# A change to a kernel

A Trainium2 kernel in Tile. Each change is traced through the code before it is run; then its result is given, and at the end why.

## The inputs

From the reference program:

~~~python
kernel_name = 'mk_vit_tower_d1_tok_img256_e98e00'
~~~

The reference program's inputs, by name, type and shape:

~~~text
x: float32 [4, 64, 512, 64]
L0_tok_W: float32 [256, 1152]
L0_attn_Wq: float32 [256, 256]
L0_attn_bq: float32 [256]
L0_attn_Wk: float32 [256, 256]
L0_attn_bk: float32 [256]
L0_attn_Wv: float32 [256, 256]
L0_attn_bv: float32 [256]
L0_attn_decay: float32 [256]
L0_attn_ln1_g: float32 [256]
L0_attn_ln1_b: float32 [256]
L0_attn_W1: float32 [1024, 256]
L0_attn_b1: float32 [1024]
L0_attn_W2: float32 [256, 1024]
L0_attn_b2: float32 [256]
L0_attn_ln2_g: float32 [256]
L0_attn_ln2_b: float32 [256]
L0_ffn_router_w: float32 [8, 256]
L0_ffn_w1: float32 [8, 256, 256]
L0_ffn_b1: float32 [8, 256]
L0_ffn_w2: float32 [8, 256, 256]
L0_ffn_b2: float32 [8, 256]
~~~

## The kernel

This version passes the check below. Parts that the changes do not touch are left out, as marked.

~~~python
from contextlib import ExitStack
from itertools import zip_longest
import numpy as np
import concourse.bass as bass
import concourse.tile as tile
from concourse import mybir
from concourse.bass import ts
from concourse.masks import make_identity
from concourse._compat import with_exitstack
F32 = mybir.dt.float32
I32 = mybir.dt.int32
U16 = mybir.dt.uint16
BF16 = mybir.dt.bfloat16
AF = mybir.ActivationFunctionType
ALU = mybir.AluOpType
AX = mybir.AxisListType
P = 128
PATCH, STRIDE = 16, 8
NF = PATCH // 2 + 1
EPS = 1e-5
TERMS = [
    list(range(0, NF, 2)) + [NF + f for f in range(2, NF - 1, 2)],
    list(range(1, NF, 2)) + [NF + f for f in range(1, NF - 1, 2)],
]
CH = len(TERMS[0]) // 2
BQ, BK, BV, DEC, G1, B1, G2, B2, MB1, EB1 = 0, 2, 4, 6, 8, 10, 12, 14, 16, 24
@with_exitstack
def vit_tower_kernel(
# ... lines 29 to 42 left out
):
    nc = tc.nc
    B, NBLK, _, XW = x.shape
    D = wtok.shape[2]
    C = P // 2
    H = w1.shape[1]
    E = rw.shape[1]
    KD, KH = D // P, H // P
    J = STRIDE // 2
    TT = 4
    G = P // TT
    BLK = TT * P
    U = TT // 2
    NV = 8
    NQ = XW // (J * NV) // TT
    S = 2 * P
    NW = wex.shape[1]
    NB = B * NBLK
    NTOK = NB * BLK
    RW = D + 4
    FIRST, DIFF, SECOND, NUMBER = D, D + 1, D + 2, D + 3
    NS = NB - 1
    PERB = 2 * BLK // S
    FULL = [max(0, PERB * n - (E - 1)) for n in range(NS)]
    FULL.append(PERB * NS + E - 1)
    REG = NTOK + S
    ROWS = E * REG
    KMAX = FULL[NS] - FULL[NS - 1]
    const = ctx.enter_context(tc.tile_pool(name="const", bufs=1))
    early = ExitStack()
    emb = early.enter_context(tc.tile_pool(name="emb", bufs=1, side="right"))
    xpool = early.enter_context(tc.tile_pool(name="xp", bufs=1, side="right"))
    p_mm = ctx.enter_context(tc.tile_pool(name="p_mm", bufs=4, space=bass.MemoryType.PSUM))
    p_tm = ctx.enter_context(tc.tile_pool(name="p_tm", bufs=3, space=bass.MemoryType.PSUM))
    p_sm = ctx.enter_context(tc.tile_pool(name="p_sm", bufs=1, space=bass.MemoryType.PSUM))
    ident = const.tile([P, P], F32)
    make_identity(nc, ident)
    def load_x(i):
        xb = xpool.tile([P, XW], F32, name="xb")
        nc.sync.dma_start(out=xb, in_=x[i // NBLK, i % NBLK])
        return xb
    wu = emb.tile([P, 5, J, D], F32)
    with tc.tile_pool(name="prep", bufs=1) as prep:
        cf = prep.tile([P, J, 2 * CH * 2], F32)
        nc.sync.dma_start(out=cf, in_=coef)
        wf = prep.tile([P, 2, CH, D], F32)
        for lo, hi in ((0, 1), (1, CH), (CH, 2 * CH)):
            to = wf.rearrange("p o k d -> p (o k) d")[:, lo:hi]
            nc.sync.dma_start(out=to, in_=wtok[:, lo:hi, :])
        xs = {0: load_x(0)}
        same = prep.tile([P, C], F32)
        nc.vector.tensor_tensor(same, ident[:, :C], ident[:, C:], ALU.add)
        shape = [P, 2 * CH * 2, C]
        mix = prep.tile([P, J, 2 * CH * 2, C], F32)
        for j in range(J):
            nc.vector.tensor_tensor(
                mix[:, j],
                cf[:, j, :].unsqueeze(2).to_broadcast(shape),
                same.unsqueeze(1).to_broadcast(shape),
                ALU.mult,
            )
        for j in range(J):
            ps = p_mm.tile([P, 2, D], F32, name="mm")
            for odd in range(2):
                for k in range(CH):
                    n = (odd * CH + k) * 2
                    nc.tensor.matmul(
                        ps[:, odd, :],
                        lhsT=mix[:, j, n : n + 2, :].rearrange("p h c -> p (h c)"),
# ... lines 112 to 120 left out
    vec = const.tile([P, vecs.shape[1]], F32)
    nc.sync.dma_start(out=vec, in_=vecs)
    wqkv_sb = const.tile([P, 3, KD, D], F32)
    nc.sync.dma_start(out=wqkv_sb, in_=wqkv.rearrange("w (k p) d -> p w k d", p=P))
    w1_sb = const.tile([P, KD, H], F32)
    nc.sync.dma_start(out=w1_sb, in_=w1.rearrange("(k p) h -> p k h", p=P))
    w2_sb = const.tile([P, KH, D], F32)
    nc.sync.dma_start(out=w2_sb, in_=w2.rearrange("(k p) d -> p k d", p=P))
    rw_sb = const.tile([P, KD, G], F32)
    nc.gpsimd.memset(rw_sb, 0.0)
    nc.sync.dma_start(out=rw_sb[:, :, :E], in_=rw.rearrange("(k p) e -> p k e", p=P))
    mb2_sb = const.tile([P, D], F32)
    nc.sync.dma_start(out=mb2_sb, in_=mb2.partition_broadcast(P))
    rc = const.tile([P, 2, P], BF16)
    with tc.tile_pool(name="marks", bufs=1) as marks:
        rc_f = marks.tile([P, 2, P], F32)
        nc.sync.dma_start(out=rc_f, in_=route_c)
        nc.gpsimd.tensor_copy(rc, rc_f)
    mhalf = const.tile([P, 2, TT], F32)
    nc.gpsimd.memset(mhalf, -0.5)
    key0 = const.tile([P, TT, E], F32)
    for e in range(E):
        nc.gpsimd.memset(key0[:, :, e : e + 1], float(E - e))
    tile_f = const.tile([P, KMAX], F32)
    nc.gpsimd.iota(tile_f, pattern=[[1, KMAX]], base=0, channel_multiplier=0, allow_small_or_imprecise_dtypes=True)
    ones_e = const.tile([P, E], F32)
    nc.gpsimd.memset(ones_e, 1.0)
    euler = const.tile([P, TT], F32)
    nc.gpsimd.memset(euler, float(np.e))
    first = const.tile([P, E + 1], F32)
    for e in range(E + 1):
        nc.gpsimd.memset(first[:, e : e + 1], float(e * REG + (S if e < E else 0)))
    ends = const.tile([P, E + 1], F32)
    cnt = ends[:, :E]
    nc.gpsimd.tensor_copy(cnt, first[:, :E])
    nc.gpsimd.memset(ends[:, E:], float(S))
    row_f = const.tile([P, 2], F32)
    nc.gpsimd.iota(row_f, pattern=[[P, 2]], base=0, channel_multiplier=1, allow_small_or_imprecise_dtypes=True)
    aside = const.tile([P, 2], F32)
    nc.gpsimd.iota(aside, pattern=[[P, 2]], base=NTOK, channel_multiplier=1, allow_small_or_imprecise_dtypes=True)
    taken = const.tile([P, E], F32)
    nc.gpsimd.memset(taken, 0.0)
    none = const.tile([P, 2, RW], F32)
    nc.gpsimd.memset(none, 0.0)
    nc.gpsimd.iota(
        none[:, :, NUMBER : NUMBER + 1].bitcast(I32), pattern=[[1, 2]], base=NTOK, channel_multiplier=2
    )
    dram = ctx.enter_context(tc.tile_pool(name="dram", bufs=1, space=bass.MemoryType.DRAM))
    one = ctx.enter_context(tc.tile_pool(name="one", bufs=1))
    two = ctx.enter_context(tc.tile_pool(name="two", bufs=2))
    three = ctx.enter_context(tc.tile_pool(name="three", bufs=3))
    four = ctx.enter_context(tc.tile_pool(name="four", bufs=4))
    six = ctx.enter_context(tc.tile_pool(name="six", bufs=6))
    five = ctx.enter_context(tc.tile_pool(name="five", bufs=5))
    twelve = ctx.enter_context(tc.tile_pool(name="twelve", bufs=12))
    small = ctx.enter_context(tc.tile_pool(name="small", bufs=2))
    def fold(w, g, b, to):
        n, M = w.shape[1], w.shape[3] // P
        room = one.tile([P, TT, 2 * D], U16, name="planes").rearrange("p t d -> p (t d)").bitcast(F32)
        turned = room[:, : n * M * G].rearrange("p (m q) -> p m q", q=G)
        columns = room[:, KH * G : (KH + KD) * G].rearrange("p (k q) -> p k q", q=G)
        nc.gpsimd.memset(columns, 0.0)
        nc.gpsimd.tensor_copy(columns[:, :, 0], vec[:, b : b + KD])
        ps = p_sm.tile([P, n * M, G], F32, name="sm")
        for i in range(n):
            for k in range(KD):
                parts = w[:, i, k, :].rearrange("p (m g q) -> p g m q", g=TT, q=G)
                for q in range(TT):
                    nc.tensor.matmul(
                        ps[ts(q, G), i * M : (i + 1) * M],
                        lhsT=columns[:, k, :],
                        rhs=parts[:, q],
                        start=k == 0,
                        stop=k == KD - 1,
                        tile_position=(0, q * G),
                    )
        nc.vector.transpose(turned.rearrange("p m q -> p (m q)"), ps.rearrange("p m q -> p (m q)"))
        nc.vector.tensor_tensor(vec[:, to : to + n * M], vec[:, to : to + n * M], turned[:, :, 0], ALU.add)
        for k in range(KD):
            nc.scalar.mul(w[:, :, k, :], w[:, :, k, :], vec[:, g + k : g + k + 1])
    class Norm:
        def __init__(self):
            self.st = small.tile([P, TT, 6], F32, name="st")
            self.mv = small.tile([P, TT, 2], F32, name="mv")
        def stats(self, src, t):
            nc.vector.bn_stats(self.st[:, t, :], src[:, t, :])
            nc.vector.bn_aggr(self.mv[:, t, :], self.st[:, t, :])
        def factors_here(self):
            self.rstd = small.tile([P, 1, TT], F32, name="rstd1")
            y, var, t = self.rstd[:, 0, :], self.mv[:, :, 1], self.st[:, :, 0]
            bits = y.bitcast(I32)
            nc.vector.tensor_scalar(var, var, EPS, None, ALU.add)
            nc.vector.tensor_scalar(bits, var.bitcast(I32), 1, None, ALU.arith_shift_right)
            nc.vector.tensor_scalar(bits, bits, -1.0, float(0x5F375A00), ALU.mult, ALU.add)
            for _ in range(3):
                nc.vector.tensor_tensor(t, y, y, ALU.mult)
                nc.vector.scalar_tensor_tensor(t, t, -0.5, var, ALU.mult, ALU.mult)
                nc.vector.scalar_tensor_tensor(y, t, 1.5, y, ALU.add, ALU.mult)
        def factors(self, twice=False):
            n = 2 if twice else 1
            self.rstd = small.tile([P, n, TT], F32, name=f"rstd{n}")
            nc.gpsimd.tensor_scalar(self.rstd[:, 0, :], self.mv[:, :, 1], EPS, None, ALU.add)
            if twice:
                nc.gpsimd.tensor_scalar(
                    self.rstd[:, 1, :], self.mv[:, :, 1], 1.0 + EPS, EPS * EPS, ALU.mult, ALU.add
                )
            nc.gpsimd.tensor_tensor(self.rstd, self.rstd, mhalf[:, 0:n, :], ALU.pow)
        def apply(self, dst, src, i=0):
            for t in range(TT):
                nc.vector.tensor_scalar(
                    dst[:, t, :D],
                    src[:, t, :],
                    self.mv[:, t, 0:1],
                    self.rstd[:, i, t : t + 1],
                    ALU.subtract,
                    ALU.mult,
                )
    def to_features(dst, src):
        for k in range(KD):
            ps = p_mm.tile([P, BLK], F32, name="mm")
            for t in range(TT):
                nc.tensor.transpose(ps[:, ts(t, P)], src[:, t, ts(k, P)], ident)
            nc.scalar.copy(dst[:, k, :], ps)
    def halves(a):
        return [a.bitcast(U16)[:, :, i : 2 * D : 2] for i in (1, 0)]
    class Turn:
        def split(self, src):
            planes = one.tile([P, TT, 2 * D], U16, name="planes")
            for i, half in enumerate(halves(src)):
                nc.scalar.copy(planes[:, :, i * D : (i + 1) * D], half)
            self.start([planes.rearrange("p t d -> p (t d)")])
        def start(self, planes):
            self.turned = one.tile([P, TT, 2, KD, P], U16, name="turned")
            n = TT // len(planes)
            for j, plane in enumerate(planes):
                to = self.turned[:, j * n : (j + 1) * n]
                nc.sync.dma_start(out=to.rearrange("p t i k q -> p (t i k) q"), in_=plane, transpose=True)
        def join(self, dst, copy):
            for k in range(KD):
                to = dst[:, k, :].bitcast(U16).rearrange("p (t q i) -> p i t q", t=TT, i=2)
                for i in range(2):
                    copy(to[:, 1 - i], self.turned[:, :, i, k, :])
    def feature_mm(w, rhs, m):
        ps = p_mm.tile([P, BLK], F32, name="mm")
        for k in range(KD):
            nc.tensor.matmul(ps, lhsT=w[:, k, ts(m, P)], rhs=rhs[:, k, :], start=k == 0, stop=k == KD - 1)
        return ps
    def rows_of(i):
        return out[ts(i, BLK), :].rearrange("(q t) d -> q t d", q=P)
    carry = const.tile([P, KD], F32)
    EARLY = 6
    class Block:
        def __init__(self, i):
            self.i = i
        def differences(self, xb):
# ... lines 276 to 281 left out
            self.xv = emb.tile([P, 5, w, NQ], F32, name="xv")
            v = [self.xv[:, i] for i in range(5)]
            def more(to, a, by, b):
                nc.vector.scalar_tensor_tensor(to, a, by, b, ALU.mult, ALU.add)
            def less(to, a, b):
                nc.vector.tensor_tensor(to, a, b, ALU.subtract)
            less(v[1], s3, s2)
            less(v[2], s2, s1)
            more(v[2], v[2], -2.0, v[1])
            more(v[1], s1, -2.0, v[1])
            yield
            less(v[3], s3, s1)
            less(v[0], s0[:, :, :NQ], s2)
            more(v[0], v[0], 2.0, v[3])
            less(v[4], s0[:, :, 1:], s2)
            more(v[4], v[3], -2.0, v[4])
            yield
        def embed(self):
            xv = self.xv.rearrange("p i (j w) n -> p i j (w n)", j=J)
            self.h = three.tile([P, TT, D], F32, name="h")
            h = [self.h[:, t, :] for t in range(TT)]
            def products(which):
                ps = p_tm.tile([P, 2, D], F32, name="tm")
                for n, i in enumerate(which):
                    for j in range(J):
                        nc.tensor.matmul(
                            ps[:, n, :], lhsT=xv[:, i, j, :], rhs=wu[:, i, j, :], start=j == 0, stop=j == J - 1
                        )
                return ps
            def scaled(to, a, by, b, op):
                nc.vector.scalar_tensor_tensor(to, a, by, b, ALU.mult, op)
            ab = emb.tile([P, 2, D], F32, name="ab")
            nc.scalar.copy(ab, products((1, 2)))
# ... lines 315 to 317 left out
            scaled(q, b, -1.0 / 3, a, ALU.add)
            yield
            ps = products((3, 0))
            c, m0 = ps[:, 0, :], ps[:, 1, :]
# ... lines 322 to 327 left out
            for t in range(TT - 1):
                norm.stats(self.h, t)
            yield
            nc.vector.tensor_tensor(h[3], products((4,))[:, 0, :], h[3], ALU.add)
            norm.stats(self.h, TT - 1)
            norm.factors(twice=True)
            yield
            self.z = one.tile([P, TT, D], F32, name="z")
            self.zz = one.tile([P, TT, D], F32, name="zz")
            norm.apply(self.zz, self.h, 1)
            norm.apply(self.z, self.h, 0)
        def split1(self):
            if self.i < EARLY:
                return
            self.turn = Turn()
            self.turn.split(self.zz)
        def features1(self):
            self.hT = two.tile([P, KD, BLK], F32, name="hT")
            if self.i < EARLY or self.i == NS:
                to_features(self.hT, self.zz)
                return
            self.turn.join(self.hT, nc.vector.tensor_copy)
        def retention(self, m):
            if m == 0:
                self.kv = one.tile([P, KD, BLK], F32, name="kv")
                self.ret = one.tile([P, KD, BLK], F32, name="ret")
            ks = two.tile([P, BLK], F32, name="ks")
            at = slice(m, m + 1)
            def tiles_order(a):
                return a.rearrange("p (r w) -> p w r", r=TT)
            def own_order(a):
                return a.rearrange("p (w r) -> p w r", r=TT)
            pk = feature_mm(wqkv_sb[:, 1], self.hT, m)
            nc.scalar.activation(own_order(ks), tiles_order(pk), AF.Identity, bias=vec[:, BK + m : BK + m + 1])
            pv = feature_mm(wqkv_sb[:, 2], self.hT, m)
            nc.vector.scalar_tensor_tensor(
                own_order(self.kv[:, m, :]),
                tiles_order(pv),
                vec[:, BV + m : BV + m + 1],
                own_order(ks),
                ALU.add,
                ALU.mult,
            )
            nc.vector.tensor_tensor_scan(
                ks,
                vec[:, DEC + m : DEC + m + 1].to_broadcast([P, BLK]),
                self.kv[:, m, :],
                0.0 if self.i % NBLK == 0 else carry[:, at],
                ALU.mult,
                ALU.add,
            )
            nc.vector.tensor_copy(carry[:, at], ks[:, BLK - 1 : BLK])
            pq = feature_mm(wqkv_sb[:, 0], self.hT, m)
            nc.vector.scalar_tensor_tensor(
                tiles_order(self.ret[:, m, :]),
                tiles_order(pq),
                vec[:, BQ + m : BQ + m + 1],
                own_order(ks),
                ALU.add,
                ALU.mult,
            )
        def residual(self):
            norm = Norm()
            for u in range(U):
                ps = p_tm.tile([P, 2, D], F32, name="tm")
                for i in range(2):
                    for k in range(KD):
                        nc.tensor.transpose(
                            ps[:, i, ts(k, P)], self.ret[:, k, ts(2 * u + i, P)], ident
                        )
                nc.vector.tensor_tensor(self.z[:, ts(u, 2), :], ps, self.z[:, ts(u, 2), :], ALU.add)
                for i in range(2):
                    norm.stats(self.z, 2 * u + i)
            norm.factors_here()
            self.zz = one.tile([P, TT, D], F32, name="zz")
            norm.apply(self.zz, self.z)
        def sum_up(self):
            nc.vector.tensor_tensor(self.h, self.h, self.z, ALU.add)
            nc.vector.tensor_tensor(self.h, self.h, mb2_sb.unsqueeze(1).to_broadcast([P, TT, D]), ALU.add)
        def split2(self):
            if self.i < EARLY:
                return
            self.turn = Turn()
            self.turn.split(self.zz)
        def features2(self):
            self.hT = two.tile([P, KD, BLK], F32, name="hT")
            if self.i < EARLY or self.i == NS:
                to_features(self.hT, self.zz)
                return
            self.turn.join(self.hT, nc.scalar.copy)
        def mlp_in(self, m):
            if m == 0:
                self.aT = one.tile([P, KH, BLK], F32, name="aT")
            ps = feature_mm(w1_sb, self.hT, m)
            nc.scalar.activation(self.aT[:, m, :], ps, AF.Relu, bias=vec[:, MB1 + m : MB1 + m + 1])
        def mlp_out(self, u, between=None):
            if u == 0:
                self.norm = Norm()
            ps = p_tm.tile([P, 2, D], F32, name="tm")
            for i in range(2):
                if i and between:
                    between()
                for k in range(KH):
                    last_product[0] = nc.tensor.matmul(
                        ps[:, i, :],
                        lhsT=self.aT[:, k, ts(u * 2 + i, P)],
                        rhs=w2_sb[:, k, :],
                        start=k == 0,
                        stop=k == KH - 1,
                    )
            nc.vector.tensor_tensor(self.h[:, ts(u, 2), :], ps, self.h[:, ts(u, 2), :], ALU.add)
            for i in range(2):
                self.norm.stats(self.h, u * 2 + i)
            if u == U - 1:
                self.norm.factors_here() if self.i >= NS - 1 else self.norm.factors()
                self.tok = one.tile([P, TT, D], F32, name="tok")
                self.norm.apply(self.tok, self.h)
                if self.i == NS:
                    nc.vector.tensor_tensor(self.h, self.h, self.tok, ALU.add)
                    return
                mean, rstd = self.norm.mv[:, :, 0], self.norm.rstd[:, 0, :]
                self.by = small.tile([P, 2, TT], F32, name="by")
                nc.vector.tensor_scalar(self.by[:, 0, :], rstd, 1.0, None, ALU.add)
                nc.vector.scalar_tensor_tensor(self.by[:, 1, :], mean, -1.0, rstd, ALU.mult, ALU.mult)
        def store(self):
            by = self.by
            for t in range(TT):
                nc.scalar.activation(
                    self.h[:, t, :],
                    self.h[:, t, :],
                    AF.Identity,
                    bias=by[:, 1, t : t + 1],
                    scale=by[:, 0, t : t + 1],
                )
            self.stored = nc.sync.dma_start(out=rows_of(self.i), in_=self.h)
            unordered("sums", self.stored, ())
        def rows(self):
            self.row = two.tile([P, TT, RW], I32, name="row")
            for i, half in enumerate(halves(self.tok)):
                nc.scalar.copy(self.row.bitcast(U16)[:, :, i * D : (i + 1) * D], half)
            nc.gpsimd.iota(
                self.row[:, :, NUMBER : NUMBER + 1],
                pattern=[[1, TT]],
                base=self.i * BLK,
                channel_multiplier=TT,
            )
        def turn3(self):
            self.turn = Turn()
            self.turn.start([self.row.bitcast(U16)[:, t, : 2 * D] for t in range(TT)])
        def join3(self):
            self.tokT = one.tile([P, KD, BLK], F32, name="tokT")
            self.turn.join(self.tokT, nc.vector.tensor_copy)
        def features3(self):
            self.tokT = one.tile([P, KD, BLK], F32, name="tokT")
            to_features(self.tokT, self.tok)
        def logits(self):
            self.lg = p_sm.tile([P, TT, G], F32, name="sm")
            for k in range(KD):
                tokens = self.tokT[:, k, :].rearrange("p (t g q) -> p g t q", t=TT, q=G)
                for g in range(TT):
                    nc.tensor.matmul(
                        self.lg[ts(g, G)],
                        lhsT=rw_sb[:, k, :],
                        rhs=tokens[:, g],
                        start=k == 0,
                        stop=k == KD - 1,
                        tile_position=(0, g * G),
                    )
        def choose(self):
            ps = self.lg
            shape = [P, TT, E]
            def wide(a):
                return a.unsqueeze(2).to_broadcast(shape)
            lg = small.tile(shape, F32, name="lg")
            top = small.tile([P, TT], F32, name="top")
            if self.i == NS:
                first_key = small.tile([P, TT], F32, name="first_key")
            else:
                first_key = self.row.bitcast(F32)[:, :, FIRST]
            turned = small.tile([P, TT, G], F32, name="turned_lg")
            nc.vector.transpose(turned.rearrange("p t g -> p (t g)"), ps.rearrange("p t g -> p (t g)"))
            nc.vector.tensor_reduce(top, turned[:, :, :E], AX.X, ALU.max)
            nc.vector.tensor_tensor(lg, turned[:, :, :E], wide(top), ALU.subtract)
            key = small.tile(shape, F32, name="key")
            self.oh = oh = small.tile([P, 2, TT, E], F32, name="oh")
            nc.vector.scalar_tensor_tensor(key, lg, 0.0, key0, ALU.is_equal, ALU.mult)
            nc.vector.tensor_reduce(first_key, key, AX.X, ALU.max)
            nc.vector.tensor_tensor(oh[:, 0], key, wide(first_key), ALU.is_equal)
            nc.vector.scalar_tensor_tensor(lg, oh[:, 0], -3.0e38, lg, ALU.mult, ALU.add)
            second = small.tile([P, TT], F32, name="second")
            nc.vector.tensor_reduce(second, lg, AX.X, ALU.max)
            nc.vector.tensor_tensor(key, lg, wide(second), ALU.is_equal)
            nc.vector.tensor_tensor(key, key, key0, ALU.mult)
            nc.vector.tensor_reduce(top, key, AX.X, ALU.max)
            nc.vector.tensor_tensor(oh[:, 1], key, wide(top), ALU.is_equal)
            dtype = F32 if self.i == NS else BF16
            self.both = small.tile(shape, dtype, name=f"both_{dtype.name}")
            nc.vector.tensor_tensor(self.both, oh[:, 0], oh[:, 1], ALU.add)
            self.ex = small.tile([P, TT], F32, name="ex")
            nc.gpsimd.tensor_tensor(self.ex, euler, second, ALU.pow)
        def weights(self, diff, second):
            share = small.tile([P, TT], F32, name="share")
            nc.vector.tensor_scalar(share, self.ex, 1.0, None, ALU.add)
            nc.vector.reciprocal(share, share)
            nc.vector.tensor_tensor(second, share, self.ex, ALU.mult)
            nc.vector.tensor_tensor(diff, share, second, ALU.subtract)
        def combine(self):
            diff = small.tile([P, TT], F32, name="diff")
            second = small.tile([P, TT], F32, name="second")
            self.weights(diff, second)
            shape = [P, TT, E]
            self.share = self.both
            nc.vector.tensor_tensor(self.share, self.both, second.unsqueeze(2).to_broadcast(shape), ALU.mult)
            first = self.oh[:, 0]
            nc.vector.tensor_tensor(first, first, diff.unsqueeze(2).to_broadcast(shape), ALU.mult)
            nc.vector.tensor_tensor(self.share, self.share, first, ALU.add)
        def place(self, at_once=True):
            oh = self.oh
            ps = p_sm.tile([P, 2, TT, E], F32, name="sm")
            for i in range(2):
                nc.tensor.matmul(ps[:, i], lhsT=rc[:, i, :], rhs=self.both, start=True, stop=True)
            before = small.tile([P, TT, E], F32, name="before")
            nc.vector.tensor_copy(before[:, 0, :], cnt)
            for t in range(TT):
                upto = cnt if t == TT - 1 else before[:, t + 1, :]
                nc.vector.tensor_tensor(upto, ps[:, 1, t, :], before[:, t, :], ALU.add)
            nc.vector.tensor_tensor(before, ps[:, 0], before, ALU.add)
            nc.vector.tensor_tensor(oh, oh, before.unsqueeze(1).to_broadcast([P, 2, TT, E]), ALU.mult)
            to = small.tile([P, 2, TT], I32, name="to")
            rowf = small.tile([P, 2, TT], F32, name="rowf")
            nc.vector.tensor_reduce(rowf, oh, AX.X, ALU.add)
            nc.vector.tensor_copy(to, rowf)
            self.weights(self.row.bitcast(F32)[:, :, DIFF], self.row.bitcast(F32)[:, :, SECOND])
            self.to, self.writes, self.put = to, [], 0
            if at_once:
                self.scatter(TT)
            return self.writes
        def scatter(self, upto, anchor=None):
            writes = self.writes
            for t in range(self.put, upto):
                for c in range(2):
                    write = nc.gpsimd.indirect_dma_start(
                        out=xbuf,
                        out_offset=bass.IndirectOffsetOnAxis(ap=self.to[:, c, t : t + 1], axis=0),
                        in_=self.row[:, t, :],
                        in_offset=None,
                    )
                    unordered("rows", write, ())
                    if anchor is not None:
                        after(write, [anchor])
                    writes.append(write)
            self.put = upto
            if upto == TT and self.i == 0:
                ahead = xbuf.rearrange("(e r) d -> e r d", e=E)[:, :S].rearrange("e (p c) d -> p e (c d)", p=P)
                zeros = none.rearrange("p c d -> p (c d)").unsqueeze(1).to_broadcast([P, E, 2 * RW])
                write = nc.sync.dma_start(out=ahead, in_=zeros.bitcast(I32))
                unordered("rows", write, ())
                writes.append(write)
                write = nc.sync.dma_start(
                    out=out[NTOK:, :].rearrange("(p c) d -> p c d", p=P), in_=none[:, :, :D]
                )
                unordered("sums", write, ())
    def after(what, others):
        for other in others:
            tc.add_manual_dep(
                what.ins,
                other.ins.name,
                mybir.DependencyInfo(mybir.DependencyClass.Sync, mybir.DependencyReason.DATA),
                reason="rows",
            )
    def unordered(name, what, others):
        tc.declare_no_dep(what.ins, group=name, keep=[o.ins for o in others], reason="rows of their own")
        after(what, others)
        tc.add_to_no_dep_group(name, what.ins)
    xbuf = dram.tile([ROWS, RW], I32, name="xbuf")
    def take(n, block, writes):
# ... lines 604 to 606 left out
        full = small.tile([P, E], F32, name="full")
# ... lines 608 to 610 left out
        whole = small.tile([P, E], I32, name="whole")
# ... lines 612 to 615 left out
        upto = small.tile([P, E + 1], F32, name="upto")
        nc.vector.memset(upto[:, 0:1], 0.0)
        nc.vector.tensor_tensor_scan(upto[:, 1:], ones_e, full, 0.0, ALU.mult, ALU.add)
        base = small.tile([P, E + 1], F32, name="base")
# ... lines 620 to 622 left out
        shape = [P, k, E]
        past = small.tile([P, KMAX, E], F32, name="past")[:, :k, :]
        nc.vector.tensor_tensor(
            past,
            tile_f[:, :k].unsqueeze(2).to_broadcast(shape),
            upto[:, 1:].unsqueeze(1).to_broadcast(shape),
            ALU.is_ge,
        )
        def along(to, of):
            step = small.tile([P, E], F32, name="step")
            nc.vector.tensor_tensor(step, of[:, 1:], of[:, :E], ALU.subtract)
            steps = one.tile([P, KMAX, E], F32, name="steps")[:, :k, :]
            nc.vector.tensor_tensor(steps, past, step.unsqueeze(1).to_broadcast(shape), ALU.mult)
            nc.vector.tensor_reduce(to, steps, AX.X, ALU.add)
        expert = small.tile([P, KMAX], F32, name="expert")[:, :k]
        nc.vector.tensor_reduce(expert, past, AX.X, ALU.add)
        table = four.tile([P, 2, KMAX], I32, name="table")[:, :, :k]
        if block.i >= NS - 1:
            nc.vector.tensor_scalar(table[:, 0, :], expert, float(E - 1), None, ALU.min)
        else:
            nc.vector.tensor_scalar(table[:, 0, :], expert, float(P), float((E - 1) * P), ALU.mult, ALU.min)
        row = small.tile([P, KMAX], F32, name="from_row")[:, :k]
# ... lines 645 to 652 left out
        else:
            end = small.tile([P, KMAX], F32, name="end")[:, :k]
# ... lines 655 to 660 left out
            before = one.tile([P, KMAX, 2], F32, name="earlier")[:, :k, :]
            nc.vector.tensor_tensor(
                before,
                row.unsqueeze(2).to_broadcast(shape),
                row_f.unsqueeze(1).to_broadcast(shape),
                ALU.is_gt,
            )
            done = one.tile([P, KMAX, 2], I32, name="done")[:, :k, :]
            nc.vector.tensor_tensor(done, before, aside.unsqueeze(1).to_broadcast(shape), ALU.mult)
        for t in range(k):
            tiles.append(Tile(table[0:1], t, block, writes if t == 0 else [], done))
    bank, loaded = [], []
    def load_bank():
        early.close()
        late = ctx.enter_context(tc.tile_pool(name="late", bufs=1, side="right"))
        bank.append(late.tile([P, E, NW], F32, name="bank"))
        for e in range(E):
            nc.scalar.dma_start(out=bank[0][:, e, :], in_=wex[ts(e, P), :])
            loaded.append(e)
            yield
    AHEAD = 4
    last_product = [None]
    tiles = []
    added = []
    class Tile:
        def __init__(self, table, t, block, writes, done):
            self.table, self.t, self.block, self.writes = table, t, block, writes
            self.done = done
        def load(self):
            t = self.t
            self.w = five.tile([P, NW], F32, name="w")
# ... lines 692 to 694 left out
            def rows():
                row = nc.sync.value_load(self.table[:, 1, t : t + 1], min_val=0, max_val=ROWS - S)
                return xbuf[bass.ds(row, S), :]
            self.xh = six.tile([P, 2 * KD, S], U16, name="xh")
            read = nc.sync.dma_start(out=self.xh, in_=rows().bitcast(U16)[:, : 2 * D], transpose=True)
            unordered("rows", read, self.writes)
            self.xg = twelve.tile([P, 2, RW - D], I32, name="xg")
            read = nc.sync.dma_start(out=self.xg, in_=rows()[:, D:].rearrange("(c p) d -> p c d", p=P))
            unordered("rows", read, self.writes)
        def there(self):
            return self.block.put == TT
        def fetch(self):
            if self.block.i >= NS - 1:
                assert len(loaded) == E
                t = self.t
                engine, copy = ((nc.vector, nc.vector.tensor_copy), (nc.scalar, nc.scalar.copy))[t % 2]
                e = engine.value_load(self.table[:, 0, t : t + 1], min_val=0, max_val=E - 1)
                copy(self.w.unsqueeze(1), bank[0][:, bass.ds(e, 1), :])
        def turn(self):
            self.xT = two.tile([P, KD, S], F32, name="xT")
            halves = self.xT.rearrange("p k s -> p (k s)").bitcast(U16).rearrange("p (k s i) -> p k s i", k=KD, i=2)
            for i in range(2):
                nc.scalar.copy(halves[:, :, :, 1 - i], self.xh[:, i * KD : (i + 1) * KD, :])
        def enter(self):
            self.ge = two.tile([P, KD, S], F32, name="ge")
            ps = p_mm.tile([P, KD, S], F32, name="mm")
            for m in range(KD):
                for k in range(KD):
                    nc.tensor.matmul(
                        ps[:, m, :],
                        lhsT=self.w[:, k * D + m * P : k * D + (m + 1) * P],
# ... lines 726 to 733 left out
        def leave(self):
            w = self.w
            self.ps = ps = p_tm.tile([P, 2, D], F32, name="tm")
            for c in range(2):
                for k in range(KD):
                    last_product[0] = nc.tensor.matmul(
                        ps[:, c, :],
                        lhsT=self.ge[:, k, ts(c, P)],
                        rhs=w[:, (2 + k) * D : (3 + k) * D],
                        start=k == 0,
                        stop=k == KD - 1,
                    )
        def sums(self):
            w, ps = self.w, self.ps
            share = small.tile([P, 2], F32, name="tile_share")
# ... lines 749 to 753 left out
            y = four.tile([P, 2, D], F32, name="y")
            nc.vector.tensor_tensor(y, ps, w[:, 4 * D : 5 * D].unsqueeze(1).to_broadcast([P, 2, D]), ALU.add)
            for c in range(2):
                nc.vector.tensor_scalar(y[:, c, :], y[:, c, :], share[:, c : c + 1], None, ALU.mult)
            number = self.xg[:, :, NUMBER - D : NUMBER - D + 1]
            if self.done is not None:
                known = small.tile([P, 2, 1], I32, name="known")
# ... lines 761 to 763 left out
            for c in range(2):
# ... lines 765 to 770 left out
                )
                unordered("sums", add, before)
                added.append(add)
    class Expert:
        def __init__(self, e, block):
            self.e, self.block = e, block
        def there(self):
            return True
        def load(self):
            self.w = bank[0][:, self.e, :]
        def fetch(self):
            pass
        def turn(self):
            pass
        def enter(self):
            self.ge = one.tile([P, KD, BLK], F32, name=("kv", "ret")[self.e % 2])
            for m in range(KD):
                ps = p_mm.tile([P, BLK], F32, name="mm")
                for k in range(KD):
                    nc.tensor.matmul(
                        ps,
                        lhsT=self.w[:, k * D + m * P : k * D + (m + 1) * P],
                        rhs=self.block.tokT[:, k, :],
                        start=k == 0,
                        stop=k == KD - 1,
# ... lines 796 to 799 left out
        def leave(self):
            w, h = self.w, self.block.h
            for u in range(U):
                ps = p_tm.tile([P, 2, D], F32, name="tm")
                for i in range(2):
                    for k in range(KD):
                        nc.tensor.matmul(
                            ps[:, i, :],
                            lhsT=self.ge[:, k, ts(2 * u + i, P)],
                            rhs=w[:, (2 + k) * D : (3 + k) * D],
                            start=k == 0,
                            stop=k == KD - 1,
                        )
                y = one.tile([P, U, D], F32, name="zz")
                nc.vector.tensor_tensor(
                    y, ps, w[:, 4 * D : 5 * D].unsqueeze(1).to_broadcast([P, 2, D]), ALU.add
                )
                for i in range(2):
                    t = 2 * u + i
                    share = self.block.share[:, t, self.e : self.e + 1]
                    nc.vector.scalar_tensor_tensor(h[:, t, :], y[:, i, :], share, h[:, t, :], ALU.mult, ALU.add)
                if self.e == E - 1:
                    queue = nc.sync if u else nc.scalar
                    store = queue.dma_start(
                        out=rows_of(self.block.i)[:, ts(u, 2), :], in_=h[:, ts(u, 2), :]
                    )
                    unordered("sums", store, ())
        def sums(self):
            pass
    at = dict(load=0, fetch=0, turn=0, enter=0, leave=0, sums=0)
    def advance(what, upto):
        while at[what] < min(upto, len(tiles)):
            if what == "load" and not tiles[at[what]].there():
                break
            getattr(tiles[at[what]], what)()
            at[what] += 1
    def expert_step(fetch=True, sums=True, load=True):
        n = at["enter"]
        if load:
            advance("load", n + AHEAD)
        assert at["load"] >= min(n + 2, len(tiles))
        advance("turn", n + 2)
        advance("enter", n + 1)
        advance("leave", n)
        if sums:
            advance("sums", n)
        if fetch:
            advance("fetch", n + AHEAD)
    blocks = [Block(i) for i in range(NB)]
    LEFT = 3
    def slot(known, load=True):
        if len(tiles) - at["enter"] > LEFT and at["enter"] + 2 <= known:
            expert_step(load=load)
    MANUAL = {
        mybir.EngineType.SP,
        mybir.EngineType.PE,
        mybir.EngineType.DVE,
        mybir.EngineType.Activation,
    }
    with tc.manual_schedule(engines=MANUAL):
        for _ in blocks[0].differences(xs.pop(0)):
            pass
        xs[1] = load_x(1)
        for i in range(NS):
            new = blocks[i]
            known = len(tiles)
            mid = blocks[i - 1] if i >= 1 else None
            old = blocks[i - 2] if i >= 2 else None
            embed = new.embed()
            next(embed)
            if at["enter"] == 0:
                advance("turn", 2)
            if mid:
                mid.features2()
            if old:
                old.rows()
                old.turn3()
            next(embed)
            next(embed)
            if mid:
                mid.sum_up()
            next(embed, None)
            slot(known, load=False)
            if old:
                old.join3()
            if i == 0:
                fold(wqkv_sb, G1, B1, BQ)
            for m in range(KH):
                if mid:
                    mid.mlp_in(m)
                if m == 1:
                    new.split1()
                    if at["enter"]:
                        advance("load", at["enter"] + AHEAD - 1)
                if m == TT - 1:
                    slot(known)
                if m == KH // 2 and old:
                    old.store()
                if m == KH - 3:
                    ahead = blocks[i + 1].differences(xs.pop(i + 1))
                    next(ahead)
                    new.features1()
                    next(ahead)
            if i == NS - 1:
                slot(known)
            if old:
                old.logits()
            for m in range(KD):
                new.retention(m)
                if old and m == 0:
                    old.choose()
            if old:
                take(old.i + 1, old, old.place(at_once=False))
                old.scatter(1)
            if i + 2 < NB:
                xs[i + 2] = load_x(i + 2)
            slot(known)
            if old:
                old.scatter(2, last_product[0])
            if mid:
                mid.mlp_out(0)
            if old:
                old.scatter(3, last_product[0])
            new.residual()
            slot(known, load=False)
            if old:
                old.scatter(4, last_product[0])
            if at["enter"] == 0:
                advance("load", 2)
            if i == 0:
                fold(w1_sb.unsqueeze(1), G2, B2, MB1)
            else:
                new.split2()
            if at["enter"]:
                advance("load", at["enter"] + AHEAD - 1)
            if mid:
                mid.mlp_out(1)
        last, mid, old = blocks[NS], blocks[NS - 1], blocks[NS - 2]
        embed = last.embed()
        next(embed)
        mid.features2()
        old.rows()
        old.turn3()
        old.store()
        next(embed)
        next(embed)
        mid.sum_up()
        next(embed, None)
        expert_step()
        weights = load_bank()
        old.join3()
        for m in range(KH):
            mid.mlp_in(m)
            if m in (1, 5):
                next(weights)
            if m == TT - 1:
                expert_step()
            if m == KH - 3:
                last.features1()
        next(weights)
        old.logits()
        old.choose()
        expert_step()
        writes = old.place()
        next(weights)
        last.retention(0)
        mid.mlp_out(0)
        next(weights)
        take(NS - 1, old, writes)
        expert_step()
        mid.mlp_out(1)
        next(weights)
        last.retention(1)
        mid.features3()
        next(weights)
        expert_step()
        mid.rows()
        mid.logits()
        mid.choose()
        next(weights)
        expert_step(fetch=False, sums=False)
        writes = mid.place()
        advance("sums", at["leave"])
        last.residual()
        expert_step(fetch=False)
        take(NS, mid, writes)
        expert_step(fetch=False)
        last.features2()
        mid.store()
        last.sum_up()
        for m in range(KH):
            last.mlp_in(m)
            if m == TT - 1:
                expert_step()
        expert_step()
        last.mlp_out(0, expert_step)
        expert_step()
        last.mlp_out(1, expert_step)
        rest = tiles[at["load"] :]
        del tiles[at["load"] :]
        for e in range(E):
            tiles.extend(rest[len(rest) * e // (E - 1) : len(rest) * (e + 1) // (E - 1)])
            tiles.append(Expert(e, last))
        expert_step()
        expert_step()
        last.features3()
        last.logits()
        last.choose()
        last.combine()
        while at["sums"] < len(tiles):
            expert_step()
def _dft():
    t = np.arange(STRIDE)[:, None]
    f = np.arange(NF)[None, :]
    a = 2 * np.pi * ((t * f) % PATCH) / PATCH
    full = np.concatenate([np.cos(a), -np.sin(a)], axis=1) / np.sqrt(PATCH)
    full = full[:, np.concatenate(TERMS)].reshape(2, STRIDE // 2, 2, CH, 2)
    full = full.transpose(4, 1, 2, 3, 0).reshape(2, STRIDE // 2, -1)
    return np.ascontiguousarray(np.repeat(full, P // 2, axis=0).astype(np.float32))
def _terms(w):
    w = w.T.reshape(2 * NF, P // 2, -1)[np.concatenate(TERMS)]
    return w.reshape(2 * CH, P, -1).transpose(1, 0, 2)
def _experts(w1, w2, b1, b2):
    E, D, _ = w1.shape
    parts = [w.reshape(E, -1, P, D).transpose(0, 2, 1, 3).reshape(E, P, -1) for w in (w1, w2)]
    tag = np.repeat(np.arange(E, 0, -1, dtype=np.float32)[:, None, None], P, axis=1)
    parts += [np.repeat(b2[:, None, :], P, axis=1), b1.reshape(E, -1, P).transpose(0, 2, 1), tag]
    return np.concatenate(parts, axis=2).reshape(E * P, -1)
def _segments(x):
    B, C, T, V = x.shape
    x = np.concatenate([x, np.repeat(x[:, :, -1:], STRIDE, axis=2)], axis=2)
    x = x.reshape(B, C, T // STRIDE + 1, 2, STRIDE // 2, V // 8, 8).transpose(0, 5, 3, 1, 4, 6, 2)
    parts = [x[..., r::4] for r in range(4)]
    parts = [p.reshape(B, V // 8, 2 * C, -1) for p in parts]
    return np.concatenate(parts, axis=3)
def kernel(**inputs):
# ... lines 1036 to 1038 left out
    def columns(v):
        return v.reshape(-1, P).T
# ... lines 1041 to 1068 left out
    B, C, T, V = a["x"].shape
    nc = bacc.Bacc("TRN2", target_bir_lowering=False, num_devices=1, dynamic_dma_scratch_size=8192)
    arrays, args = {}, []
    for name, v in given.items():
        arrays[f"in_{name}"] = np.ascontiguousarray(v)
        args.append(nc.dram_tensor(f"in_{name}", v.shape, F32, kind="ExternalInput").ap())
    n, D = B * V * (T // STRIDE), a["tok_W"].shape[0]
    shape = (n + 256, D)
    args.append(nc.dram_tensor("out_0", shape, F32, kind="ExternalOutput").ap())
# ... lines 1078 to 1082 left out
~~~

## The check

Each version is built for the chip and then run in the instruction-level simulator with its race detector on. The run must end, and the outputs must be finite and agree with the reference within bounds. A version can fail by a data race, a semaphore race, a deadlock, NaN or inf, wrong values, a read of memory that it has not written, or a refusal by the build. The simulator fills memory that was never written with NaN and refuses most reads of bytes that still belong to an earlier tile. Tile gives a tile its slot at its first write; tiles of one tag take their slots in the order in which the code first writes them, while other ready work may be reordered; a deadlock over slots is found when the kernel is built. The race detector takes semaphore waits and drains, with what follows from them, as order. Queue order serves between TensorE's matmuls and transposes, except in the row-tile case below; on another engine it does not order a compute instruction's write after an earlier compute instruction's read, whatever the distance. It also counts as data races, when nothing orders them, two engines on one PSUM bank and 32-partition quadrant, reads included; two matmuls from different row tiles of one tiling mode into one bank and quadrant; and two Pool instructions in which different Q7 cores both read or both write the same 16 partitions, the cores being counted from each operand's start partition. A wait on an engine's compute instruction covers its earlier compute instructions. Most reads of SBUF or PSUM bytes last written under another tensor's name are refused, padding included.

## Change 1, to the kernel above

~~~diff
--- before.py
+++ after.py
@@ -77,6 +77,10 @@
     p_sm = ctx.enter_context(tc.tile_pool(name="p_sm", bufs=1, space=bass.MemoryType.PSUM))
     ident = const.tile([P, P], F32)
     make_identity(nc, ident)
+    for _ in range(2):
+        ps = p_mm.tile([P, TT, P], F32, name="mm")
+        for t in range(TT):
+            nc.tensor.transpose(ps[:, t, :], ident, ident)
     def load_x(i):
         xb = xpool.tile([P, XW], F32, name="xb")
         nc.sync.dma_start(out=xb, in_=x[i // NBLK, i % NBLK])
@@ -174,14 +178,13 @@
     five = ctx.enter_context(tc.tile_pool(name="five", bufs=5))
     twelve = ctx.enter_context(tc.tile_pool(name="twelve", bufs=12))
     small = ctx.enter_context(tc.tile_pool(name="small", bufs=2))
-    def fold(w, g, b, to):
+    def fold(w, g, b, to, room, ps):
         n, M = w.shape[1], w.shape[3] // P
-        room = one.tile([P, TT, 2 * D], U16, name="planes").rearrange("p t d -> p (t d)").bitcast(F32)
         turned = room[:, : n * M * G].rearrange("p (m q) -> p m q", q=G)
         columns = room[:, KH * G : (KH + KD) * G].rearrange("p (k q) -> p k q", q=G)
         nc.gpsimd.memset(columns, 0.0)
         nc.gpsimd.tensor_copy(columns[:, :, 0], vec[:, b : b + KD])
-        ps = p_sm.tile([P, n * M, G], F32, name="sm")
+        ps = ps.rearrange("p m d -> p (m d)")[:, : n * M * G].rearrange("p (m q) -> p m q", q=G)
         for i in range(n):
             for k in range(KD):
                 parts = w[:, i, k, :].rearrange("p (m g q) -> p g m q", g=TT, q=G)
@@ -833,18 +836,24 @@
                 break
             getattr(tiles[at[what]], what)()
             at[what] += 1
-    def expert_step(fetch=True, sums=True, load=True):
+    def expert_halves(fetch=True, sums=True, load=True):
         n = at["enter"]
         if load:
             advance("load", n + AHEAD)
         assert at["load"] >= min(n + 2, len(tiles))
         advance("turn", n + 2)
         advance("enter", n + 1)
+        yield
         advance("leave", n)
         if sums:
             advance("sums", n)
         if fetch:
             advance("fetch", n + AHEAD)
+    def run(steps):
+        for _ in steps:
+            pass
+    def expert_step(**how):
+        run(expert_halves(**how))
     blocks = [Block(i) for i in range(NB)]
     LEFT = 3
     def slot(known, load=True):
@@ -869,21 +878,26 @@
             next(embed)
             if at["enter"] == 0:
                 advance("turn", 2)
-            if mid:
+            if i > 1:
                 mid.features2()
             if old:
                 old.rows()
                 old.turn3()
             next(embed)
+            if i == 1:
+                mid.features2()
             next(embed)
             if mid:
                 mid.sum_up()
+            if i == 0:
+                for w, g, b, to, name in ((wqkv_sb, G1, B1, BQ, "tok"), (w1_sb.unsqueeze(1), G2, B2, MB1, "tokT")):
+                    shape = [P, KD, BLK] if name == "tokT" else [P, TT, D]
+                    room = one.tile(shape, F32, name=name).rearrange("p a b -> p (a b)")
+                    fold(w, g, b, to, room, p_tm.tile([P, 2, D], F32, name="tm"))
             next(embed, None)
             slot(known, load=False)
             if old:
                 old.join3()
-            if i == 0:
-                fold(wqkv_sb, G1, B1, BQ)
             for m in range(KH):
                 if mid:
                     mid.mlp_in(m)
@@ -926,9 +940,7 @@
                 old.scatter(4, last_product[0])
             if at["enter"] == 0:
                 advance("load", 2)
-            if i == 0:
-                fold(w1_sb.unsqueeze(1), G2, B2, MB1)
-            else:
+            if i:
                 new.split2()
             if at["enter"]:
                 advance("load", at["enter"] + AHEAD - 1)
@@ -950,7 +962,7 @@
         old.join3()
         for m in range(KH):
             mid.mlp_in(m)
-            if m in (1, 5):
+            if m in (1, 3, 5, 7):
                 next(weights)
             if m == TT - 1:
                 expert_step()
@@ -966,21 +978,24 @@
         mid.mlp_out(0)
         next(weights)
         take(NS - 1, old, writes)
-        expert_step()
+        next(weights)
         mid.mlp_out(1)
-        next(weights)
         last.retention(1)
+        beside = expert_halves(fetch=False)
+        next(beside)
         mid.features3()
-        next(weights)
-        expert_step()
         mid.rows()
+        advance("leave", at["enter"] - 1)
         mid.logits()
         mid.choose()
-        next(weights)
+        run(beside)
         expert_step(fetch=False, sums=False)
         writes = mid.place()
         advance("sums", at["leave"])
         last.residual()
+        expert_step(fetch=False, sums=False)
+        expert_step(fetch=False, sums=False)
+        advance("sums", at["leave"])
         expert_step(fetch=False)
         take(NS, mid, writes)
         expert_step(fetch=False)
~~~

### Trace

1. The diff, hunk by hunk.
 - Warm-up: two p_mm "mm" tiles, each with four transposes of `ident`, never read.
 - `fold` now receives `room` and `ps`; the "planes" and "sm" tiles go, and `ps` is viewed flat.
 - `expert_step` becomes the generator `expert_halves` with one yield, plus `run`.
 - At i == 1 `features2` moves one `next(embed)` later. Both folds move to i == 0, before the last embed segment, using tags "tok"/"tokT" and two p_tm "tm" tiles.
 - The old fold calls go; `if i:` guards `split2`.
 - `next(weights)` runs at m in (1, 3, 5, 7).
 - In the tail one `expert_step()` becomes `next(weights)`, one becomes `beside` around `features3`/`choose`, and two `expert_step(fetch=False, sums=False)` plus an `advance("sums", ...)` are added.

2. Sizes. BQ=0 and BK=2 give KD=2, so D=256. MB1=16 and EB1=24 give KH=8. BLK=512, S=256, PERB=2*512/256=4, G=32. The passing code calls `next(weights)` 2+1+1+1+1+1+1=8 times and asserts `len(loaded) == E`; together with the final load order this gives E=8.

3. Warm-up. [P, 4, 128] F32 is 2 KiB, one bank. Input and identity are both `ident`, written by `make_identity` first. Nobody reads the result, and later "mm" writers are also TensorE, whose matmuls the Trainium skill says start and complete in program order. Closed.

4. Does `room` fit the fold? "tok" is 4*256=1024 floats and "tokT" 2*512=1024. `columns` ends at (8+2)*32=320. `turned` is 3*2*32=192, then 8*32=256, below the 256 where `columns` starts. `columns` is memset whole before the matmuls read it, and `turned` is written by the transpose before `turned[:, :, 0]` is read.

5. The fold's PSUM. A "tm" tile holds 512 floats; 192 and 256 are used. Four column tiles write four quadrants; within a quadrant group i ends at k=1 before group i+1 starts, so the clearing of bits over bank × quadrant, as the Trainium skill gives it, harms nothing. Embed's earlier three "tm" tiles are consumed by ACT or DVE instructions issued before the fold. Two folds and three slots form no cycle. The engines are DVE and ACT reading PSUM; GpSimd touches only SBUF.

6. Do later users of those weights still see them folded? wqkv is scaled before `retention` at i=0, and w1 before `mlp_in` at i=1. "tok" is next written by block 0's `mlp_out(1)`, "tokT" by `join3` at i=2. These follow the folds' last readers through tile releases.

7. `features2` at i=1 reads block 0's `zz` (one slot). The next `zz` is written in the last embed segment, issued after the third `next(embed)`; `features2` stands before that third call. It closes.

8. Bank loads: the new nexts number 4 (m=1,3,5,7) +1 after the loop +1 after `old.place()` +1 after `mlp_out(0)` +1 after `take(NS - 1, ...)` = 8. All E loads are issued before `take(NS, ...)`, so the assertion in `fetch` holds. `early.close()` still happens at m=1, after the last embed.

9. Now the step counts. How many tiles stand un-entered at each point? The body of `take` is partly left out; FULL and KMAX give its tile counts as FULL[n]-FULL[n-1], that is 0, 1, 4, 4, ..., and finally 4NS+7-(4NS-4-7)=18=KMAX.
 - i=3: one tile, total 1.
 - i=4: known=1, total 5; slots need enter+2<=1, so none runs; 5 remain.
 - i=5: known=5; two slots give enter=2, 3 remain; `take` adds 4, 7 remain; slots at 2+2<=5 and 3+2<=5 give enter=4, 5 remain.
 - i=6: known=9, enter 4→6, take to 13, enter 8, 5 remain.
 The loop thus repeats with 5 remaining at its end. The extra slot at i=NS-1 finds 3 remaining and does nothing.

10. Tail before the edited part: steps after embed, at m=3 and after `old.choose()` bring 5 to 2. `take(NS - 1, old, writes)` adds 4, giving 6. Name these tiles a..a+5, with enter=a.

11. Unedited tail as a control: four steps before `take(NS, ...)` enter a..a+3. `expert_step(fetch=False)` after it enters a+4. The step at m=TT-1 enters a+5 and ends with `advance("fetch", n + AHEAD)`, upto a+9, which fetches a+6, a+7, a+8. The next step enters a+6, already fetched. The margin is exactly one step.

12. Edited tail: `beside` enters a; `expert_step(fetch=False, sums=False)` a+1; the two added steps a+2 and a+3; `expert_step(fetch=False)` a+4. That is five. After `take(NS, mid, writes)` the next `expert_step(fetch=False)` enters a+5. The step at m=TT-1 has n=a+6 and runs `advance("enter", n + 1)`, entering a+6, the first tile of `mid`.

13. Who writes a+6's `w`? `load` allocates `self.w = five.tile([P, NW], F32, name="w")`; three lines after it are left out. `fetch` has `if self.block.i >= NS - 1:` and copies the bank into all of `self.w`; `mid.i` is NS-1. Is there an earlier fetch? Every step between `take(NS, ...)` and this one has `fetch=False`, and steps before `take` had no such tile in the list. The m=TT-1 step itself calls `advance("fetch", n + AHEAD)` only after `advance("enter", ...)`. So the matmul `lhsT=self.w[:, k * D + m * P : ...]` stands ahead of the copy that fills it, and program order makes the read precede its only printed writer.

14. Could the unseen lines in `load` fill it? For these blocks table row 0 is `expert` unscaled, an index for the bank, while other blocks get expert*P for rows of `wex`. A complete load there would make the whole-tile copy needless. The printed evidence makes the tile unwritten at that point.

15. Other tail limits. Loading tile a+5 at n=a+2 needs w of tile a released: `advance("sums", at["leave"])` after `mid.place()` has reached a+1. At n=a+3 there is no a+6 yet to load. Two "tm" tiles wait for sums across the added steps, within three slots. `assert at["load"] >= min(n + 2, len(tiles))` holds with len a+6.

16. Weighing. Folds, warm-up, bank loads and slots close. The one extra step before `take(NS, ...)` uses up the one-step margin of the fetch, certain on every schedule because the order is fixed in Python. The forecast is a read of an expert weight tile never written before its first matmul.

Verdict before the run: it reads memory that it has not written, or goes out of bounds (chance of passing: 6 in 100).

### Result

The version read memory that it had not written, or went out of bounds.

~~~text
RuntimeError: Attempt to read data for sbuf tensor w_19202 (id: 2483) accessed memory that's potentially conflicting with
  - w_18420 (line 694, id: 2375)
~~~

## Trying a fix

Steps 12 and 13 found it: w_19202 is tile a+6's weight tile, unfetched. w_18420, allocated at line 694, is an earlier holder of those bytes, likely a+1's. The fetch must stand in the step entering a+5, after `take(NS, mid, writes)`.

~~~diff
--- before.py
+++ after.py
@@ -999,5 +999,5 @@
         expert_step(fetch=False)
         take(NS, mid, writes)
-        expert_step(fetch=False)
+        expert_step()
         last.features2()
         mid.store()
~~~

With n=a+5 the step loads and fetches a+6, a+7 and a+8 before a+6 is entered, as the unedited tail did. Five slots suffice, since the sums of a+4 and all earlier tiles stand before those copies. All 8 bank loads have been issued, so the assertion holds. The new risk is small; a fault in the moved folds or the deferred sums could still have been hidden, though the trace closes them. Chance of passing: 88 in 100.

The patched version passed the check.

The run confirms that fetching in the step that enters a+5 cures the fault; the patched version was not run on a chip. "The fetch must stand in the step entering a+5" is too strong: a separate `advance("fetch", ...)` before the `expert_step()` at `m == TT - 1` would also precede a+6's entry. The patch gives up only the late fetch: the bank copies now stand ahead of `last.features2()` and `mid.store()`. That w_18420 was a+1's stays likely.

## Why change 1 failed

The rule comes from the message and the stated check: most reads of bytes still belonging to an earlier tile are refused. Before the change, four steps before `take(NS, mid, writes)` left the entry of a+5 to the step at `m == TT - 1`, whose fetch reached a+6 to a+8 in time. On a chip (not run) the code's order would multiply by another tile's weights.

The trace in hindsight. The forecast was right, by the true cause. Steps 11 and 12 decided it, and they hold: the margin was one step, and the change used it up. Recounted, the tail agrees: 5 tiles remaining, less 3 steps, plus 4 gives 6; the fetch at n=a+5 reaches a+8 in the patched version; the bank gets 8 `next(weights)` calls before and after the change. Steps 13 and 14 rested partly on left-out lines of `load`, inferring that nothing there fills the tile for `mid`; the failing run agrees with that. The tile counts of steps 9 and 10 rest on `FULL`, since part of `take` is left out.

To carry over. When a software-pipelined step is added ahead of a tile-producing call, recount which step first enters the new tiles, and check that their fetch, in an earlier step or in a call of its own, stands before it, given that fetch runs after enter within a step.
